# A change to a kernel

A Trainium2 kernel in raw Bass. Each change is traced through the code before it is run; then its result is given, and at the end why.

## The inputs

From the reference program:

~~~python
kernel_name = 'mk_conv_seq_d2_conv_nchw512_101b3e'
~~~

The reference program's inputs, by name, type and shape:

~~~text
x: float32 [8, 512, 32, 32]
L0_conv_gn_w: float32 [512]
L0_conv_gn_b: float32 [512]
L0_conv_qkv_w: float32 [1536, 512]
L0_conv_qkv_b: float32 [1536]
L0_conv_proj_w: float32 [512, 512]
L0_conv_proj_b: float32 [512]
L1_conv_wq: float32 [512, 512]
L1_conv_wk: float32 [512, 512]
L1_conv_wv: float32 [512, 512]
L1_conv_wo: float32 [512, 512]
L1_conv_ln_w: float32 [512]
L1_conv_ln_b: float32 [512]
~~~

## The kernel

This version passes the check below. Parts that the changes do not touch are left out, as marked.

~~~python
from contextlib import ExitStack
from dataclasses import dataclass
import numpy as np
import concourse.bass as bass
from concourse import mybir
ALU = mybir.AluOpType
ACT = mybir.ActivationFunctionType
F32 = mybir.dt.float32
F32R = mybir.dt.float32r
AX_X = mybir.AxisListType.X
P = 128
HALF = 512
BATCH, C, N = 8, 512, 1024
CT = C // P
NT = N // P
HEADS, HD = 8, 64
PAIRS = HEADS // 2
GROUP = C // 32
GN_EPS = 1e-5
ATT_SCALE = HD ** -0.5
class Count:
    def __init__(self, keys, step=1):
        self.value = {k: (n + 1) * step for n, k in enumerate(keys)}
        assert len(self.value) == len(keys)
    def __call__(self, key):
        return self.value[key]
ALL_HEADS, ALL_PAIRS = BATCH * HEADS, BATCH * PAIRS
STEPS = NT
TILES = ALL_HEADS * STEPS
# ... lines 30 to 32 left out
HALF_UNITS = (0, 1)
# ... lines 34 to 41 stand in the diff
    at = {}
    def put(h, s, u, parts=HALF_UNITS):
        at.setdefault((h, s), []).append((u, parts))
# ... lines 45 to 47 left out
    for g in range(ALL_PAIRS):
        a, b, n, b0 = 2 * g, 2 * g + 1, g + 1, g // PAIRS
# ... lines 50 to 58 stand in the diff
        for name, i in (("k", 0), ("k", 1), ("q", 0), ("q", 1), ("v", 0), ("v", 1)):
            at_step, whole = begin[name, i]
# ... lines 61 to 70 left out
UNIT_ORDER = PROLOGUE + [u for h in range(ALL_HEADS) for s in range(STEPS) for u in UNITS.get((h, s), [])] + EPILOGUE
# ... lines 72 to 75 left out
PIECES = list(dict.fromkeys(piece_of(u) for u in UNIT_ORDER if u[0] in "vkqo" and u[0] != "vt"))
W_SLOTS = 2
FRESH = [m for m, piece in enumerate(PIECES) if piece_index(piece) not in map(piece_index, PIECES[:m])]
# ... lines 79 to 84 left out
def max_tile(h, s):
    if s < AHEAD:
        return h, NT - AHEAD + s
# ... lines 88 to 95 stand in the diff
        if e not in last:
            events.append((e, closed))
        last[e] = at
# ... lines 99 to 101 left out
    for h in range(ALL_HEADS):
        for s in range(STEPS):
            block = max_tile(h, s)
            at += 7
            if block:
                take(("m", *block, 0), before(h, s))
# ... lines 108 to 116 stand in the diff
    return events, last
# ... lines 118 to 126 left out
BANK, HAD_BANK = assign_banks()
# ... lines 128 to 133 stand in the diff
    ctx: ExitStack
    programs: dict
# ... lines 136 to 138 left out
def attention_layer(nc, x, w_pieces, bias_half, bias_v, bias_o, gn_wb, x1, consts):
    ident, gmat, s_const = consts
    ctx, places = ExitStack(), ExitStack()
    def sb(name, shape, dt=F32):
        return places.enter_context(nc.sbuf_tensor(name, shape, dt))
    def sem(name):
        return ctx.enter_context(nc.semaphore(name))
    wh = sb("w_high", [P, W_SLOTS, CT * P], F32R)
    wl = sb("w_low", [P, W_SLOTS, CT * P], F32R)
    xs = sb("x_tiles", [P, CT, N])
    hh = sb("h_high", [P, CT, N], F32R)
    hl = sb("h_low", [P, CT, N], F32R)
    k1 = sb("k_high_low", [P, 4, N], F32R)
# ... lines 152 to 163 stand in the diff
    v32 = sb("v_full", [P, HALF])
    mcol = sb("row_max", [P, 2, 2, NT])
# ... lines 166 to 169 left out
    bst = sb("bn_parts", [P, 2, 6])
# ... lines 171 to 178 stand in the diff
    ring, pv = tiles[:, 0:2, :], tiles[:, 2, HALF:N]
    banks = [tiles[:, 2, 0:HALF], tiles[:, 3, 0:HALF], tiles[:, 3, HALF:N]]
# ... lines 181 to 183 left out
    s_unit, s_sc, s_max, s_phu, s_plu = (sem(n) for n in ("s_unit", "s_sc", "s_max", "s_phu", "s_plu"))
    s_ph, s_p32, s_kqh, s_v32, s_vh, s_nd, s_oh, s_hh, s_rawh = (
        sem(n) for n in ("s_ph", "s_p32", "s_kqh", "s_v32", "s_vh", "s_nd", "s_oh", "s_hh", "s_rawh"))
    s_mtop = sem("s_mtop")
    s_mrow = [sem(f"s_mrow{i}") for i in range(2)]
    s_pl, s_mx, s_kql, s_vl, s_x1, s_rec, s_bn, s_mv, s_gst, s_gab, s_h32, s_dset, s_rawl = (
        sem(n) for n in ("s_pl", "s_mx", "s_kql", "s_vl", "s_x1", "s_rec", "s_bn", "s_mv", "s_gst", "s_gab",
                         "s_h32", "s_dset", "s_rawl"))
    s_on, s_ol, s_hl, s_rstd = (sem(n) for n in ("s_on", "s_ol", "s_hl", "s_rstd"))
# ... lines 193 to 202 stand in the diff
    unit = Count(UNIT_ORDER)
    kq = Count([u for u in UNIT_ORDER if u[0] in ("k", "q")])
    vv = Count([u for u in UNIT_ORDER if u[0] == "v"])
    vt = Count([u for u in UNIT_ORDER if u[0] == "vt"])
# ... lines 207 to 214 left out
    xout = Count(list(range(BATCH)), 16)
    def fill_of(u):
# ... lines 217 to 229 stand in the diff
        return (w, 1) if w < EARLY else (EARLY + (w - EARLY) % 2, (w - EARLY) // 2 + 1)
    def tensor(pe, then):
        mm = nc.tensor.matmul
        def max_count(h, i, n):
            return (h * NT + i) * 2 + n + 1
        def fill_free(u):
            w = HAD_BANK[u]
            if w is None:
                return
            if w[0] == "m":
                pe.wait_ge(s_mx, max_count(*w[1:]))
            elif w[0] == "g":
                pe.wait_ge(s_gst, gst((w[1], "mean" if w[2] == 0 else "var")))
            elif w[0] == "v":
                pe.wait_ge(s_v32, vv(w))
            elif w[0] == "vt":
# ... lines 246 to 251 stand in the diff
            i = u[-1]
            fill = fill_of(u)
            m = PIECES.index(piece_of(u))
            slot = m % W_SLOTS
            high, low = (oh, ol) if u[0] == "o" else (hh, hl)
# ... lines 257 to 312 left out
        def take_max(h, i, n):
# ... lines 314 to 321 left out
            mm(max_bank(h, i, n)[:, :], q1[:, q_slot(h), first:first + HALF - 3:4], k1[:, k_slot(h), n * HALF:(n + 1) * HALF],
               start=True, stop=True).then_inc(s_max, 1)
# ... lines 324 to 330 stand in the diff
                pe.wait_ge(s_kql, kq(("q", h // 2, s // 4)))
# ... lines 332 to 342 left out
            for n in range(2):
# ... lines 344 to 352 stand in the diff
            if t % (2 * STEPS) == 0:
# ... lines 354 to 369 stand in the diff
            if t > 1:
# ... lines 371 to 376 left out
            if t > 0:
# ... lines 378 to 383 stand in the diff
            if u == ("v", 0, 0):
                for i in range(4):
                    for n in range(2):
                        take_first_max(i, n)
# ... lines 388 to 394 stand in the diff
        weigh_low(TILES - 2)
        weigh_high(TILES - 1)
        weigh_low(TILES - 1)
        def last_output(t, out):
            m = PIECES.index(("o", BATCH - 1, t))
            slot = m % W_SLOTS
            pe.wait_ge(s_w[slot], 32 * (m // W_SLOTS))
            pe.wait_ge(s_ol, ALL_PAIRS)
            pe.wait_ge(s_oh, ALL_PAIRS)
            for i in range(2):
                cols = slice(i * HALF, (i + 1) * HALF)
                for c in range(CT):
                    w1, w2 = wh[:, slot, c * P:(c + 1) * P], wl[:, slot, c * P:(c + 1) * P]
                    mm(out[:, cols], w1, oh[:, c, cols], start=(c == 0), stop=False)
# ... lines 409 to 415 stand in the diff
            i, use = place_use(w)
# ... lines 417 to 419 left out
            nc.scalar.activation(high, raw, ACT.Copy).then_inc(s_rawh, 1)
        def exps(t):
            r = t % 2
            act.wait_ge(s_sc, t + 1)
# ... lines 424 to 442 stand in the diff
            act.wait_ge(s_unit, unit(u))
            cols = slice(i * HALF, (i + 1) * HALF)
            for a in range(2):
                h = 2 * n + a
                if kind == "q" and h > 2:
                    act.wait_ge(s_sc, (h - 3) * STEPS + 4 * (i + 1))
# ... lines 449 to 453 left out
        def v_full(u):
            p = u[1] % PAIRS
            act.wait_ge(s_unit, unit(u))
            if vv(u) > 1:
                act.wait_ge(s_unit, unit(("vt", *V_BEFORE[u])))
            nc.scalar.activation(v32[:, :], fill_of(u)[:, :], ACT.Identity, bias=bv[:, p:p + 1]).then_inc(s_v32, 1)
# ... lines 460 to 466 stand in the diff
            act.wait_ge(s_gab, b + 1)
            a, c = gs[:, 6, t:t + 1], gs[:, 7, t:t + 1]
            nc.scalar.activation(xs[:, t, :], xs[:, t, :], ACT.Identity, bias=c, scale=a).then_inc(s_h32, 1)
        def normed_high(b, t):
            if b > 0 and t >= 1:
                act.wait_ge(s_unit, unit(("v", PAIRS * b - 1, 1)))
# ... lines 473 to 475 left out
                act.wait_ge(s_h32, h32((b, t)))
# ... lines 477 to 482 stand in the diff
                kq_high(u)
            elif u[0] == "v":
                v_full(u)
            elif u[0] == "vt":
                v_high(u)
# ... lines 488 to 494 stand in the diff
            b = h // HEADS + 1
            if h % HEADS == 5 and b < BATCH and 1 <= s <= 4:
                normed_full(b, s - 1)
            if h % HEADS == 5 and b < BATCH and s >= 5:
# ... lines 499 to 505 stand in the diff
            if h == ALL_HEADS - 2:
# ... lines 507 to 516 left out
            act.wait_ge(s_split[w], 32)
# ... lines 518 to 524 stand in the diff
        def split_low(w):
            raw, high, low = place(w)
            dve.wait_ge(s_rawh, w + 1)
            tt(low, raw, high.bitcast(F32), ALU.subtract).then_inc(s_rawl, 1)
# ... lines 529 to 546 left out
        def p_low(t):
            r = t % 2
# ... lines 549 to 555 stand in the diff
            dve.wait_ge(s_kqh, kq(u))
            cols = slice(i * HALF, (i + 1) * HALF)
            for a in range(2):
# ... lines 559 to 561 left out
                to = q2[0:HD] if kind == "q" else k1[HD:P]
                high = q1[0:HD] if kind == "q" else k1[0:HD]
                last = stt(out=to[:, w, cols], in0=fill[a * HD:(a + 1) * HD, :],
                           scalar=bh[:, bias:bias + 1], in1=high[:, w, cols].bitcast(F32),
                           op0=ALU.add, op1=ALU.subtract)
            last.then_inc(s_kql, 1)
# ... lines 568 to 576 stand in the diff
            tt(to[:, 1, m, :], raw2[:, n // CT, m, :], to[:, 0, m, :].bitcast(F32), ALU.subtract
               ).then_inc(s_raw2l, 1)
        def last_residual(t, out):
            dve.wait_ge(s_unit, unit(("o", BATCH - 1, t, 1)))
# ... lines 581 to 630 left out
        def normed_low(b, t):
            dve.wait_ge(s_hh, bt((b, t)))
            tt(hl[:, t, :], xs[:, t, :], hh[:, t, :].bitcast(F32), ALU.subtract).then_inc(s_hl, 1)
        def o_low(g):
# ... lines 635 to 644 stand in the diff
            block = max_tile(h, s)
            if t > 0:
                behind = before(h, s)
                done = max_tile(*behind)
                if done:
                    reduce_max(*done, 1)
# ... lines 651 to 656 stand in the diff
                for u in UNITS.get(behind, []):
                    unit_low(u)
            if b < BATCH:
# ... lines 660 to 663 left out
                if h % HEADS == 5 and s >= 6:
# ... lines 665 to 674 stand in the diff
                product_low((t - 1) % STEPS)
# ... lines 676 to 703 left out
        for h in range(ALL_HEADS):
# ... lines 705 to 739 stand in the diff
        def load_raw(w):
# ... lines 741 to 763 left out
        def twins(u):
# ... lines 765 to 767 left out
            for a in range(2):
                w = (q_slot if kind == "q" else k_slot)(2 * n + a)
                to, high = (q1[HD:P], q1[0:HD]) if kind == "q" else (k2[0:HD], k1[0:HD])
                sp.dma_start(to[:, w, cols].bitcast(F32), high[:, w, cols].bitcast(F32)).then_inc(s_twin[kind, i], 16)
        def max_to_row(h, i):
            sp.wait_ge(s_mtop, 2 * h + i + 1)
# ... lines 774 to 791 stand in the diff
            if h > 1:
                sp.wait_ge(s_ol, h // 2)
            sp.dma_start(on[a * HD:(a + 1) * HD, :], rrow[a:a + 1, :].broadcast_to([HD, N])).then_inc(s_rb[a], 16)
# ... lines 795 to 801 left out
        def load_residual(b, t):
            if b + 1 < BATCH:
                sp.wait_ge(s_hl, bt((b + 1, t)))
            else:
                sp.wait_ge(s_raw2l, 2 * CT)
            sp.dma_start(xs[:, t, :], x[b, t * P:(t + 1) * P, :]).then_inc(s_xin[t], 16)
# ... lines 808 to 813 left out
        def step(h, s):
# ... lines 815 to 826 left out
                    load_x(1, c)
# ... lines 828 to 838 stand in the diff
                    m = PIECES.index(piece_of(u)) + W_SLOTS
                    if m < len(PIECES):
                        load_piece(m)
                if u[0] == "o" and u[3] == 0 and u[2] > 0:
# ... lines 843 to 851 stand in the diff
            if h == ALL_HEADS - 3 and s == 0:
# ... lines 853 to 876 left out
        max_to_row(0, 0)
# ... lines 878 to 893 stand in the diff
             turned=unit(("vt", ALL_PAIRS - 1, 1)))))
# ... lines 895 to 907 left out
def round_order(i):
# ... lines 909 to 916 stand in the diff
    elif i == 0:
        order = [("qt", b), ("kt", b), ("rows", t), ("xs", a), ("s", b), ("q", a), ("at", b), ("u", b)]
    elif i == 1:
        order = [("k", b), ("t", 0, t), ("qt", b), ("kt", b), ("t", 1, t), ("t", 2, t), ("t", 3, t),
# ... lines 921 to 923 left out
        order = [("q", b), ("t", 0, t), ("t", 1, t), ("id", a), ("k", b), ("t", 2, t), ("t", 3, t), ("e", 3, before),
                 ("qt", b), ("kt", b), ("x", 0, c), ("x", 1, c), ("rows", t), ("x", 2, c), ("x", 3, c), ("xs", a),
                 ("s", b), ("e", 0, c), ("e", 1, c), ("at", b), ("e", 2, c), ("u", b)]
    else:
        order = [("q", b), ("id", a), ("k", b), ("e", 3, before), ("qt", b), ("kt", b), ("x", 0, c), ("x", 1, c),
                 ("x", 2, c), ("x", 3, c), ("xs", a), ("s", b), ("e", 0, c), ("at", b), ("e", 1, c), ("u", b),
                 ("e", 2, c)]
    if i == BATCH:
        order.append(("e", 3, c))
    return [u for u in order if u[-1] is not None]
SPLIT1 = ("qt", "kt", "at", "xs")
# ... lines 935 to 941 stand in the diff
    for u in UNITS1:
        i = until.index(min(until))
        slot[u], last[u] = i, holder[i]
        at += TIME1[u[0]][0]
        free = at + HELD1.get(u, TIME1[u[0]][1])
# ... lines 947 to 951 left out
def top_layer(nc, x1, y, raw4, ln_wb, shapes_only, ident):
    first = FIRST.pop()
    mem, told = first.shared, first.signals
    with first.ctx as ctx:
        def sb(name, shape, dt=F32):
            return ctx.enter_context(nc.sbuf_tensor(name, shape, dt))
        def sem(name):
            return ctx.enter_context(nc.semaphore(name))
# ... lines 960 to 998 left out
        ring = mem["tiles"]
        xtok = [nc.dram_tensor(f"token_major{i}", [N, C], F32).ap() for i in range(4)]
        s_unit, s_load_w = sem("s_unit1"), sem("s_load_w")
# ... lines 1002 to 1006 left out
        a_w, d_w, s_wr, a_wqk, p_wqk, s_lnb = (
            sem(n) for n in ("a_w", "d_w", "s_wr", "a_wqk", "p_wqk", "s_lnb"))
        s_gath = [sem(f"s_gath{r}") for r in range(RT)]
        s_scat = [sem(f"s_scat{r}") for r in range(RT)]
        s_tokd = [sem(f"s_tokd{i}") for i in range(2)]
        s_back = [sem(f"s_back{i}") for i in range(2)]
        s_in = [sem(f"s_x1in{c}") for c in range(CT)]
# ... lines 1014 to 1020 stand in the diff
        ids = Count([(k, b) for b in ALL for k in (0, 1, "whole")])
        ln = Count([(w, k, b) for b in ALL for w in "qk"
                    for k in ("s0", "a0", "s1", "a1", "eps", "w0", "b0", "w1", "b1")])
        sf = Count([(k, b) for b in ALL for k in ("scale", "probe", "zero", "guard", "clip", "max", "neg", "recip",
# ... lines 1025 to 1037 stand in the diff
                    else:
                        pe.wait_ge(told["s_kql"], told["units_read"][0])
                        pe.wait_ge(told["s_vl"], told["units_read"][1])
                else:
                    b = w[-1]
                    if w[0] == "t":
# ... lines 1044 to 1049 stand in the diff
                        pe.wait_ge(d_cnt, cn((("c", NT - 1), b)))
                    elif w[0] == "id":
                        pe.wait_ge(d_id, ids((1, b)))
                    elif w[0] == "x":
                        pe.wait_ge(d_xl, CT * b + w[1] + 1)
                    elif w[0] == "e":
                        pe.wait_ge(d_y, CT * b + w[1] + 1)
                    elif w[0] == "u":
                        pe.wait_ge(a_z, b + 1)
                    elif w[0] in ("q", "k"):
                        pe.wait_ge(d_ln, ln((w[0], "w1", b)))
                    elif w[0] == "s":
                        pe.wait_ge(d_sm, sf(("scale", b)))
                    else:
                        pe.wait_ge(d_lo, lo(w))
                return slot(u)
# ... lines 1066 to 1172 left out
            for i in ROUNDS:
                for u in round_order(i):
# ... lines 1175 to 1185 left out
                    elif kind == "xs":
                        for r in range(RT):
                            pe.wait_ge(s_gath[r], 16 * (b + 1))
# ... lines 1189 to 1194 stand in the diff
                        pe.wait_ge(a_wqk, 1)
# ... lines 1196 to 1213 left out
        def second_scalar(act, last_o_high):
# ... lines 1215 to 1262 left out
            def weights_high(i):
                act.wait_ge(s_wr, 16 * (i + 1))
                act_((wq_row, wk_row)[i][:, 0:CT * C], raw_row, ACT.Copy).then_inc(a_wqk, 1)
            for i in ROUNDS:
                if 0 < i < BATCH:
                    rows_high(i)
# ... lines 1269 to 1280 stand in the diff
                        weighed(u)
                    elif u[0] == "s":
                        exps(u[1])
                    elif u[0] in SPLIT1:
# ... lines 1285 to 1291 stand in the diff
                           at=[flat(a_t[:, i, :, :]) for i in range(2)])
            def guard(b):
                dve.wait_ge(a_sq, NT * (b + 1))
                v.tensor_scalar(impf[:, :], imp[:, 0, :], 0.0, 0.0, ALU.mult, ALU.is_equal).then_inc(d_imp, 1)
# ... lines 1296 to 1299 left out
            def count(b, t):
                src = slot(("rows", b))
                if t == 0:
                    dve.wait_ge(s_unit, unit(("rows", b)))
                mine = imp[:, 1, t:t + 1]
                ones = junk[:, t % 2, :]
                if t > 1:
                    dve.wait_ge(d_cnt, cn((("c", t - 2), b)))
                if t > 0:
                    v.tensor_scalar(ones[:, 0:t * P], src[:, 0:t * P], mine, 0.0, ALU.is_ge, ALU.add,
                                    accum_out=cnt[:, 0, t:t + 1])
                v.tensor_scalar(ones[:, t * P:N], src[:, t * P:N], mine, 0.0, ALU.is_gt, ALU.add,
                                accum_out=cnt[:, 1, t:t + 1])
                v.scalar_tensor_tensor(out=equal[:, t % 2, :], in0=src[:, t * P:(t + 1) * P], scalar=mine,
                                       in1=lower[:, :], op0=ALU.is_equal, op1=ALU.mult,
                                       accum_out=cnt[:, 2, t:t + 1]).then_inc(d_cnt, 1)
# ... lines 1316 to 1412 left out
            def product_low(j):
                src = slot(("w", j, 0))
                dve.wait_ge(s_unit, unit(("w", j, 0)))
# ... lines 1416 to 1426 stand in the diff
            numbers(0)
            last_residual(1, slot(("o", 1, 0)))
# ... lines 1429 to 1524 left out
            def rstd(w, b):
                pool.wait_ge(d_ln, ln((w, "eps", b)))
                nc.gpsimd.tensor_tensor(rs[:, 1, :], rs[:, 0, :], rs[:, 2, :], ALU.pow).then_inc(p_pow, 1)
# ... lines 1528 to 1576 left out
        def load(sp, b):
            for c in range(CT):
                if b > 0:
                    sp.wait_ge(s_unit, unit(("t", CT - 1, b - 1)))
                else:
                    sp.wait_ge(told["s_sc"], (ALL_HEADS - 2) * STEPS)
                sp.wait_ge(*told["stored"](b, c))
                sp.dma_start(x1f[c], x1[b, c * P:(c + 1) * P, :]).then_inc(s_in[c], 16)
        def second_sync_early(sp):
            load(sp, 0)
# ... lines 1587 to 1593 stand in the diff
                    sp.wait_ge(d_y, n - 1)
                else:
                    sp.wait_ge(*told["stored"](BATCH - 1, 2 + n))
# ... lines 1597 to 1605 left out
            def store_tokens(b, i):
                sp.wait_ge(a_tok, CT * b + i + 1)
                if i == 0 and b > 3:
                    for j in range(2):
                        sp.wait_ge(s_back[j], 16 * (b - 3))
                sp.dma_start(xtok[b % 4][2 * i * P:(2 * i + 2) * P, :].rearrange("(a p) c -> p a c", p=P),
                             tok[:, i % 2, :].rearrange("p (a c) -> p a c", a=2)).then_inc(s_tokd[i % 2], 16)
# ... lines 1613 to 1616 left out
            def load_weights(i):
                if i == 0:
                    sp.wait_ge(told["s_on"], ALL_HEADS)
                else:
# ... lines 1621 to 1628 stand in the diff
            store_tokens(0, 3)
# ... lines 1630 to 1692 left out
def make_constants(nc, ctx):
    ident = ctx.enter_context(nc.sbuf_tensor("identity", [P, P], F32))
# ... lines 1695 to 1724 left out
    order = np.arange(P)
# ... lines 1726 to 1750 left out
~~~

## The check

Each version is built for the chip and then run in the instruction-level simulator with its race detector on. The run must end, and the outputs must be finite and agree with the reference within bounds. A version can fail by a data race, a semaphore race, a deadlock, NaN or inf, wrong values, a read of memory that it has not written, or a refusal by the build. The simulator fills memory that was never written with NaN and refuses most reads of bytes that still belong to an earlier tile.

## Change 1, to the kernel above

~~~diff
--- before.py
+++ after.py
@@ -34,8 +34,8 @@
 def begins(k0, k1, q0, q1, v0, v1, vt0, vt1, whole=()):
     begin = {("k", 0): k0, ("k", 1): k1, ("q", 0): q0, ("q", 1): q1, ("v", 0): v0, ("v", 1): v1}
     return {**{u: (s, u in whole) for u, s in begin.items()}, ("vt", 0): vt0, ("vt", 1): vt1}
-PAIR_STEPS = (begins(0, 1, 6, 8, 2, 3, 3, 5, whole=(("k", 0), ("k", 1), ("v", 0), ("q", 1))),
-              begins(1, 3, 5, 8, 10, 12, 12, 14),
+PAIR_STEPS = (begins(0, 1, 6, 8, 2, 3, 3, 5, whole=(("k", 0), ("k", 1), ("v", 0))),
+              begins(2, 4, 6, 8, 10, 12, 12, 14),
               begins(0, 3, 6, 8, 10, 12, 12, 14),
               begins(2, 4, 6, 8, 10, 12, 12, 14))
 def parts_by_step():
@@ -50,9 +50,10 @@
         kind = g % PAIRS
         if kind == 0 and g > 0:
             o = [("o", b0 - 1, t, i) for t in range(CT) for i in range(2)]
-            for s in range(7):
-                put(b, 1 + s, o[s])
-            put(a + 2, 0, o[7])
+            for s in range(6):
+                put(b, 2 + s, o[s])
+            for s in range(2):
+                put(a + 2, s, o[6 + s])
         if n == ALL_PAIRS:
             continue
         begin = PAIR_STEPS[kind]
@@ -88,8 +89,12 @@
     return (h + 1, s - AHEAD) if h + 1 < ALL_HEADS else None
 def before(h, s):
     return (h, s - 1) if s else (h - 1, STEPS - 1)
+def den_half(h, s):
+    if s == 7:
+        return "d", h, 0
+    return ("d", h - 1, 1) if s == 3 and h > 0 else None
 BANKS = 3
-READ_BEHIND = dict(m=8, k=26, q=26, v=12, vt=28, o=26, g=22)
+READ_BEHIND = dict(m=8, k=26, q=26, v=12, vt=28, o=26, g=22, d=16)
 def bank_events():
     events, at, last = [], 0, {}
     def take(e, closed=None):
@@ -108,9 +113,12 @@
             for u, parts in PARTS.get((h, s), []):
                 at += {"g": 1, "vt": 2}.get(u[0], 6 * len(parts))
                 take(u)
-            at += 5
+            at += 3
             if block:
                 take(("m", *block, 1))
+            if den_half(h, s):
+                at += 4
+                take(den_half(h, s))
     for u in EPILOGUE:
         at += 12
         take(u)
@@ -128,6 +136,8 @@
 def q_slot(h):
     return h % 3
 def k_slot(h):
+    return h % 4
+def v_slot(h):
     return h % 4
 @dataclass
 class FirstLayer:
@@ -152,12 +162,12 @@
     k2 = sb("k_high_one", [P, 4, N], F32R)
     q1 = sb("q_high_high", [P, 3, N], F32R)
     q2 = sb("q_low_max", [P, 3, N], F32R)
-    v1 = sb("v_high", [P, 2, NT, 3, HD], F32R)
-    v2 = sb("v_low", [P, 2, NT, 3, HD], F32R)
+    vp = sb("v_parts", [P, 4, NT, 2, HD], F32R)
+    p_full = sb("p_full", [P, 4, N])
     ph = sb("p_high", [P, 2, N], F32R)
     pl = sb("p_low", [P, 2, N], F32R)
-    sb("spare", [P, 2, N])
-    nd = sb("num_den", [P, 2, N])
+    p_sum = sb("p_sum", [P, 2, HALF])
+    nd = sb("numerators", [P, N])
     on = sb("o_normed", [P, N])
     oh = sb("o_high", [P, PAIRS, N], F32R)
     ol = sb("o_low", [P, PAIRS, N], F32R)
@@ -171,8 +181,8 @@
     mv = sb("mean_var", [P, CT, 2])
     carry = sb("carry", [P, 1])
     gs = sb("gn_small", [P, 9, CT])
-    dcol = sb("den_columns", [P, 2, NT])
     rcol = sb("rec_columns", [P, 2, NT])
+    ones = sb("ones", [P, CT])
     rrow = nc.dram_tensor("rec_rows", [2, N], F32).ap()
     w_split = nc.dram_tensor("w_split", [4 * PAIRS, 2, P, CT * P], F32).ap()
     tiles = ctx.enter_context(nc.psum_tensor("tiles", [P, 4, N], F32))
@@ -193,10 +203,12 @@
     s_raw = [sem(f"s_raw{i}") for i in range(EARLY + 2)]
     s_split = [sem(f"s_split{i}") for i in range(EARLY + 2)]
     s_pset, s_f32 = sem("s_pset"), sem("s_f32")
+    s_fold, s_den, s_ndl = (sem(n) for n in ("s_fold", "s_den", "s_ndl"))
+    s_acc = [sem(f"s_acc{i}") for i in range(2)]
     s_raw2, s_raw2h, s_raw2l = sem("s_prod_raw"), sem("s_prod_high"), sem("s_prod_low")
     s_w = [sem(f"s_w{i}") for i in range(W_SLOTS)]
     s_twin = {(kind, i): sem(f"s_twin_{kind}{i}") for kind in "kq" for i in range(2)}
-    s_dcol, s_rrow, s_rb = ([sem(f"{n}{a}") for a in range(2)] for n in ("s_dcol", "s_rrow", "s_rb"))
+    s_rrow, s_rb = ([sem(f"{n}{a}") for a in range(2)] for n in ("s_rrow", "s_rb"))
     s_xin = [sem(f"s_xin{i}") for i in range(CT)]
     s_xout = [sem(f"s_xout{i}") for i in range(CT)]
     s_par = sem("s_par")
@@ -217,13 +229,22 @@
         return banks[BANK[u]]
     def max_bank(h, i, n):
         return banks[BANK["m", h, i, n]]
+    def rows_of(a):
+        return slice(a * HD, (a + 1) * HD)
+    LAST = 2 * ALL_HEADS - 1
+    fold = Count([(j, n) for j in range(LAST) for n in ("b", "d0", "d1")] +
+                 [(LAST, n) for n in ("b", "c0", "c1", "d0", "d1")])
+    def sums_of(j):
+        return p_sum[:, j % 2, :].rearrange("p (c m) -> p m c", c=4)
+    def block_of(slot, n):
+        return p_full[:, slot, n * HALF:(n + 1) * HALF].rearrange("p (m c) -> p m c", c=4)
     h32 = Count([(0, 0)] + [(b, t) for b in range(1, BATCH) for t in range(CT)])
     def place(w):
         if w < W_SLOTS:
             return on[:, w * HALF:(w + 1) * HALF], wh[:, w, :], wl[:, w, :]
         if w < EARLY:
             a, cols = (w - W_SLOTS) // 2, slice((w % 2) * HALF, (w % 2 + 1) * HALF)
-            return nd[:, a, cols], ph[:, a, cols], pl[:, a, cols]
+            return p_full[:, a, cols], ph[:, a, cols], pl[:, a, cols]
         i = (w - EARLY) % 2
         return (xs[:, 2 * i, 0:HALF], xs[:, 2 * i, HALF:N].bitcast(F32R), xs[:, 2 * i + 1, 0:HALF].bitcast(F32R))
     def place_use(w):
@@ -246,6 +267,8 @@
                 pe.wait_ge(s_vl, vt(w))
             elif w[0] == "o":
                 pe.wait_ge(s_x1, oo(w))
+            elif w[0] == "d":
+                pe.wait_ge(s_rec, 2 * w[1] + w[2] + 1)
             else:
                 pe.wait_ge(s_kql, kq(w))
         def project(u, parts):
@@ -324,7 +347,7 @@
         def scores(h, s):
             t, wk, wq = h * STEPS + s, k_slot(h), q_slot(h)
             if t > 1:
-                pe.wait_ge(s_pl, t - 1)
+                pe.wait_ge(s_p32, t - 1)
             else:
                 pe.wait_ge(s_mx, 2 * (NT - AHEAD))
             if h % 2 == 0 and s % 4 == 0:
@@ -344,9 +367,8 @@
                 last = mm(out[:, n * HALF:(n + 1) * HALF], k2[0:HD + 1, wk, keys[n]], q2[0:HD + 1, wq, queries],
                           start=False, stop=True)
             last.then_inc(s_sc, 1)
-        def weights_of(v, t, n):
-            h, j = t // STEPS, 2 * (t % 4) + n
-            return v[:, (h // 2) % 2, j, h % 2:h % 2 + 2, :].rearrange("p a d -> p (a d)")
+        def weights_of(t, n):
+            return vp[:, v_slot(t // STEPS), 2 * (t % 4) + n, :, :].rearrange("p a d -> p (a d)")
         def weigh_high(t):
             if t % 4 == 0 and t > 0:
                 pe.wait_ge(s_nd, t // 4)
@@ -354,16 +376,20 @@
                 pe.wait_ge(s_vl, vt(("vt", t // (2 * STEPS), 1)))
             pe.wait_ge(s_ph, t + 1)
             for n in range(2):
-                p = ph[:, t % 2, n * HALF:(n + 1) * HALF]
-                mm(pv[:, :], weights_of(v1, t, n), p, start=(t % 4 == 0 and n == 0), stop=False)
-                last = mm(pv[:, :], weights_of(v2, t, n), p, start=False, stop=False)
+                last = mm(pv[:, :], weights_of(t, n), ph[:, t % 2, n * HALF:(n + 1) * HALF],
+                          start=(t % 4 == 0 and n == 0), stop=False)
             last.then_inc(s_phu, 1)
         def weigh_low(t):
             pe.wait_ge(s_pl, t + 1)
             for n in range(2):
-                last = mm(pv[:, :], weights_of(v1, t, n), pl[:, t % 2, n * HALF:(n + 1) * HALF],
+                last = mm(pv[:, :], weights_of(t, n), pl[:, t % 2, n * HALF:(n + 1) * HALF],
                           start=False, stop=(t % 4 == 3 and n == 1))
             last.then_inc(s_plu, 1)
+        def denominators(j, out):
+            pe.wait_ge(s_fold, fold((j, "d1")))
+            for c in range(4):
+                last = mm(out[:, c * CT:(c + 1) * CT], p_sum[:, j % 2, c * P:(c + 1) * P], ones[:, :], start=True, stop=True)
+            last.then_inc(s_den, 1)
         def step(h, s):
             t = h * STEPS + s
             block = max_tile(h, s)
@@ -378,6 +404,10 @@
                 weigh_high(t - 1)
             if block:
                 take_max(*block, 1)
+            d = den_half(h, s)
+            if d:
+                fill_free(d)
+                denominators(2 * d[1] + d[2], banks[BANK[d]][:, :])
         pe.wait_ge(s_const, 5)
         for u in PROLOGUE:
             unit_work(u)
@@ -388,7 +418,7 @@
             if u == ("v", 0, 1):
                 for n in range(2):
                     take_first_max(4, n)
-        pe.wait_ge(s_pset, 3)
+        pe.wait_ge(s_pset, 2)
         for h in range(ALL_HEADS):
             for s in range(STEPS):
                 step(h, s)
@@ -409,7 +439,7 @@
                     mm(out[:, cols], w1, ol[:, c, cols], start=False, stop=False)
                     last = mm(out[:, cols], w2, oh[:, c, cols], start=False, stop=(c == CT - 1))
                 last.then_inc(s_unit, 1)
-        then(pe, last_output)
+        then(pe, last_output, denominators)
     def scalar(act, then):
         def split_high(w):
             raw, high, _ = place(w)
@@ -424,19 +454,26 @@
             if t > 1:
                 act.wait_ge(s_phu, t - 1)
             nc.scalar.activation(ph[:, r, :], ring[:, r, :], ACT.Exp, scale=ATT_SCALE).then_inc(s_ph, 1)
-            nc.scalar.activation(ring[:, r, :], ring[:, r, :], ACT.Exp, scale=ATT_SCALE).then_inc(s_p32, 1)
+            j = t // 4 - 1
+            if j >= 0:
+                if t % 2 == 0:
+                    act.wait_ge(s_acc[t % 4 // 2], 16 * (j + 1))
+                else:
+                    act.wait_ge(s_fold, fold((j, "b" if t % 4 == 1 else "d1")))
+            nc.scalar.activation(p_full[:, t % 4, :], ring[:, r, :], ACT.Exp, scale=ATT_SCALE).then_inc(s_p32, 1)
         def product_high(n):
             to, m = (wv_p, wo_p)[n // CT], n % CT
             if n == 0:
                 act.wait_ge(s_unit, unit(last_unit(("v", ALL_PAIRS - 1))))
             act.wait_ge(s_raw2, 16 * (n // CT + 1))
             nc.scalar.activation(to[:, 0, m, :], raw2[:, n // CT, m, :], ACT.Copy).then_inc(s_raw2h, 1)
-        def numer_denom(t):
-            h, i = t // STEPS, (t % STEPS) // 4
-            act.wait_ge(s_plu, t + 1)
+        def parts_low(j):
+            h, i = j // 2, j % 2
+            act.wait_ge(s_plu, 4 * j + 4)
             if i == 0 and h > 1:
                 act.wait_ge(s_on, h - 1)
-            nc.scalar.activation(nd[:, h % 2, i * HALF:(i + 1) * HALF], pv[:, :], ACT.Copy).then_inc(s_nd, 1)
+            nc.scalar.activation(nd[rows_of(h % 2), i * HALF:(i + 1) * HALF], pv[HD:P, :], ACT.Copy
+                                 ).then_inc(s_ndl, 1)
         def kq_high(u):
             kind, n, i = u
             fill = fill_of(u)
@@ -460,7 +497,10 @@
         def v_high(u):
             n, i = u[1], u[2]
             act.wait_ge(s_unit, unit(u))
-            nc.scalar.activation(v1[:, n % 2, 4 * i:4 * i + 4, 0:3:2, :],
+            if n > 1:
+                act.wait_ge(s_plu, (2 * n - 2) * STEPS)
+            heads = slice(v_slot(2 * n), v_slot(2 * n) + 2)
+            nc.scalar.activation(vp[:, heads, 4 * i:4 * i + 4, 0, :].rearrange("p a j d -> p j a d"),
                                  fill_of(u)[:, :].rearrange("p (j a d) -> p j a d", j=4, a=2),
                                  ACT.Copy).then_inc(s_vh, 1)
         def normed_full(b, t):
@@ -477,6 +517,8 @@
             nc.scalar.activation(hh[:, t, :], xs[:, t, :], ACT.Copy).then_inc(s_hh, 1)
         def o_high(g):
             act.wait_ge(s_on, 2 * g + 2)
+            if g % PAIRS == 0 and g > 0:
+                act.wait_ge(s_unit, unit(("o", g // PAIRS - 1, CT - 1, 1)))
             nc.scalar.activation(oh[:, g % PAIRS, :], on[:, :], ACT.Copy).then_inc(s_oh, 1)
         def unit_high(u):
             if u[0] in ("k", "q"):
@@ -488,7 +530,7 @@
         def step(h, s):
             t = h * STEPS + s
             if t % 4 == 1 and t > 1:
-                numer_denom(t - 2)
+                parts_low(t // 4 - 1)
             exps(t)
             for u in UNITS.get((h, s), []):
                 unit_high(u)
@@ -499,7 +541,7 @@
                 normed_high(b, s - 5)
             if h % HEADS == 6 and b < BATCH and s == 0:
                 normed_high(b, CT - 1)
-            if h % 2 == 0 and h > 0 and s == 7:
+            if h % 2 == 1 and h > 1 and s == 0:
                 o_high(h // 2 - 1)
             if t + EARLY < len(FRESH):
                 split_high(t + EARLY)
@@ -518,7 +560,7 @@
         for h in range(ALL_HEADS):
             for s in range(STEPS):
                 step(h, s)
-        numer_denom(TILES - 1)
+        parts_low(2 * ALL_HEADS - 1)
         then(act, lambda: o_high(ALL_PAIRS - 1))
     def vector(dve, then):
         stt, tt = nc.vector.scalar_tensor_tensor, nc.vector.tensor_tensor
@@ -549,7 +591,12 @@
             dve.wait_ge(s_p32, t + 1)
             if t > 1:
                 dve.wait_ge(s_plu, t - 1)
-            tt(pl[:, r, :], ring[:, r, :], ph[:, r, :].bitcast(F32), ALU.subtract).then_inc(s_pl, 1)
+            tt(pl[:, r, :], p_full[:, t % 4, :], ph[:, r, :].bitcast(F32), ALU.subtract).then_inc(s_pl, 1)
+        def add_parts(j):
+            h, i = j // 2, j % 2
+            dve.wait_ge(s_ndl, j + 1)
+            to = nd[rows_of(h % 2), i * HALF:(i + 1) * HALF]
+            tt(to, pv[0:HD, :], to, ALU.add).then_inc(s_nd, 1)
         def kq_low(u):
             kind, n, i = u
             fill = fill_of(u)
@@ -568,9 +615,10 @@
         def v_low(u):
             n, i = u[1], u[2]
             dve.wait_ge(s_vh, vt(u))
-            js = slice(4 * i, 4 * i + 4)
-            tt(v2[:, n % 2, js, 0:3:2, :], fill_of(u)[:, :].rearrange("p (j a d) -> p j a d", j=4, a=2),
-               v1[:, n % 2, js, 0:3:2, :].bitcast(F32), ALU.subtract).then_inc(s_vl, 1)
+            js, heads = slice(4 * i, 4 * i + 4), slice(v_slot(2 * n), v_slot(2 * n) + 2)
+            high, low = (vp[:, heads, js, e, :].rearrange("p a j d -> p j a d") for e in range(2))
+            tt(low, fill_of(u)[:, :].rearrange("p (j a d) -> p j a d", j=4, a=2), high.bitcast(F32), ALU.subtract
+               ).then_inc(s_vl, 1)
         def product_low(n):
             to, m = (wv_p, wo_p)[n // CT], n % CT
             dve.wait_ge(s_raw2h, n + 1)
@@ -635,10 +683,12 @@
             dve.wait_ge(s_on, 2 * g + 2)
             dve.wait_ge(s_oh, g + 1)
             tt(ol[:, g % PAIRS, :], on[:, :], oh[:, g % PAIRS, :].bitcast(F32), ALU.subtract).then_inc(s_ol, 1)
-        def reciprocal(h):
-            a = h % 2
-            dve.wait_ge(s_dcol[a], 16 * (h // 2 + 1))
-            nc.vector.reciprocal(rcol[:, a, :], dcol[:, a, :]).then_inc(s_rec, 1)
+        def reciprocal(j, den):
+            h, i = j // 2, j % 2
+            dve.wait_ge(s_den, j + 1)
+            if i == 0 and h > 1:
+                dve.wait_ge(s_rrow[h % 2], 16 * (h // 2))
+            nc.vector.reciprocal(rcol[:, h % 2, 4 * i:4 * i + 4], den[:, 0:4 * CT:CT]).then_inc(s_rec, 1)
         def step(h, s):
             t = h * STEPS + s
             b = h // HEADS + 1
@@ -651,6 +701,10 @@
                     if done[1] % 4 == 3:
                         top_of_halves(done[0], done[1] // 4)
                 p_low(t - 1)
+            if t % 4 == 1 and t > 1:
+                add_parts(t // 4 - 1)
+            if t % 4 == 0 and t > 4:
+                reciprocal(t // 4 - 2, banks[BANK[den_half(*behind)]])
             if block:
                 reduce_max(*block, 0)
             if t > 0:
@@ -665,10 +719,8 @@
                     normed_low(b, s - 6)
                 if h % HEADS == 6 and s < 2:
                     normed_low(b, s + 2)
-            if h % 2 == 1 and h > 1 and s == 0:
+            if h % 2 == 1 and h > 1 and s == 1:
                 o_low(h // 2 - 1)
-            if h > 0 and s == 3:
-                reciprocal(h - 1)
             if t > 0 and t - 1 + EARLY < len(FRESH):
                 split_low(t - 1 + EARLY)
             if t - 1 >= (ALL_HEADS - 2) * STEPS and t - 1 < (ALL_HEADS - 1) * STEPS:
@@ -705,35 +757,72 @@
             for s in range(STEPS):
                 step(h, s)
         p_low(TILES - 1)
-        reciprocal(ALL_HEADS - 1)
-        then(dve, lambda: o_low(ALL_PAIRS - 1), last_residual)
+        add_parts(2 * ALL_HEADS - 1)
+        then(dve, lambda out: reciprocal(2 * ALL_HEADS - 1, out), lambda: o_low(ALL_PAIRS - 1), last_residual)
     def gpsimd(pool, then):
+        add = nc.gpsimd.tensor_tensor
+        def add_early(j):
+            pool.wait_ge(s_pl, 4 * j + 2)
+            nc.gpsimd.dma_start(p_full[:, 1, :], p_full[:, 0, :], accum_op=ALU.add).then_inc(s_acc[0], 16)
+        def add_late(j):
+            pool.wait_ge(s_pl, 4 * j + 4)
+            nc.gpsimd.dma_start(p_full[:, 3, :], p_full[:, 2, :], accum_op=ALU.add).then_inc(s_acc[1], 16)
+        def fold_early(j):
+            pool.wait_ge(s_acc[0], 16 * (j + 1))
+            if j > 1:
+                pool.wait_ge(s_den, j - 1)
+            add(sums_of(j), block_of(1, 0), block_of(1, 1), ALU.add).then_inc(s_fold, 1)
+        def fold_late(j):
+            pool.wait_ge(s_acc[1], 16 * (j + 1))
+            pool.wait_ge(s_fold, fold((j, "b")))
+            add(sums_of(j), sums_of(j), block_of(3, 0), ALU.add).then_inc(s_fold, 1)
+            pool.wait_ge(s_fold, fold((j, "d0")))
+            add(sums_of(j), sums_of(j), block_of(3, 1), ALU.add).then_inc(s_fold, 1)
+        def fold_last(j, slot, names, behind):
+            pool.wait_ge(s_p32, 4 * j + slot + 1)
+            for n in range(2):
+                pool.wait_ge(s_fold, fold((j, behind)))
+                add(sums_of(j), sums_of(j), block_of(slot, n), ALU.add).then_inc(s_fold, 1)
+                behind = names[n]
         def normalise(h):
             a = h % 2
-            rows = slice(a * HD, (a + 1) * HD)
+            rows = rows_of(a)
             pool.wait_ge(s_rb[a], 16 * (h // 2 + 1))
             pool.wait_ge(s_nd, 2 * h + 2)
-            if a == 1:
-                pool.wait_ge(s_rstd, min((h + 3) // HEADS + 1, BATCH))
-            nc.gpsimd.tensor_tensor(on[rows, :], nd[rows, a, :], on[rows, :], ALU.mult).then_inc(s_on, 1)
+            nc.gpsimd.tensor_tensor(on[rows, :], nd[rows, :], on[rows, :], ALU.mult).then_inc(s_on, 1)
         def rstd(b):
             pool.wait_ge(s_gst, gst((b, "var")))
-            if b > 0:
-                pool.wait_ge(s_on, HEADS * (b - 1) + 4)
             nc.gpsimd.tensor_tensor(gs[:, 5, :], gs[:, 4, :], gs[:, 0, :], ALU.pow).then_inc(s_rstd, 1)
-        nc.gpsimd.memset(v1[:, :, :, 1, :].bitcast(F32), 1.0).then_inc(s_pset, 1)
+        nc.gpsimd.memset(ones[:, :], 1.0).then_inc(s_pset, 1)
         pool.wait_ge(s_pset, 1)
-        nc.gpsimd.memset(v2[:, :, :, 1, :].bitcast(F32), 0.0).then_inc(s_pset, 1)
+        nc.gpsimd.memset(k2[HD:HD + 1, :, :].bitcast(F32), -1.0).then_inc(s_pset, 1)
         pool.wait_ge(s_pset, 2)
-        nc.gpsimd.memset(k2[HD:HD + 1, :, :].bitcast(F32), -1.0).then_inc(s_pset, 1)
-        pool.wait_ge(s_pset, 3)
         pool.wait_ge(s_dset, 1)
         rstd(0)
-        for h in range(1, ALL_HEADS):
+        pool.wait_ge(s_rstd, 1)
+        for h in range(ALL_HEADS):
             b = h // HEADS + 1
-            if h % HEADS == 5 and b < BATCH:
-                rstd(b)
-            normalise(h - 1)
+            for i in range(2):
+                j = 2 * h + i
+                add_early(j)
+                if j > 0:
+                    pool.wait_ge(s_fold, fold((j - 1, "d1")))
+                if h % HEADS == 4 and i == 1 and b < BATCH:
+                    rstd(b)
+                    pool.wait_ge(s_rstd, b + 1)
+                if h % 2 == 0 and h > 0:
+                    normalise(h - 2 + i)
+                    pool.wait_ge(s_on, h - 1 + i)
+                fold_early(j)
+                if j < LAST:
+                    add_late(j)
+                    fold_late(j)
+        fold_last(LAST, 2, ("c0", "c1"), "b")
+        pool.wait_ge(s_fold, fold((LAST, "c1")))
+        normalise(ALL_HEADS - 2)
+        pool.wait_ge(s_on, ALL_HEADS - 1)
+        fold_last(LAST, 3, ("d0", "d1"), "c1")
+        pool.wait_ge(s_fold, fold((LAST, "d1")))
         normalise(ALL_HEADS - 1)
         then(pool)
     def sync(sp, early, then, raw4):
@@ -774,18 +863,13 @@
             row = q2[HD:HD + 1, q_slot(h), i * HALF:(i + 1) * HALF].bitcast(F32)
             sp.dma_start(row.rearrange("o (p k) -> o p k", p=P), mtop[:, h % 2, 4 * i:4 * i + 4].bitcast(F32)
                          ).then_inc(s_mrow[i], 16)
-        def den_to_columns(h):
-            a = h % 2
-            row = (1 - a) * HD
-            sp.wait_ge(s_nd, 2 * h + 2)
-            sp.dma_start(dcol[:, a, :], nd[row:row + 1, a, :].rearrange("o (p k) -> o p k", p=P)
-                         ).then_inc(s_dcol[a], 16)
         def rec_to_row(h):
             a = h % 2
-            sp.wait_ge(s_rec, h + 1)
+            sp.wait_ge(s_rec, 2 * h + 2)
             if h > 1:
                 sp.wait_ge(s_rb[a], 16 * (h // 2))
-            sp.dma_start(rrow[a:a + 1, :].rearrange("o (p k) -> p (o k)", p=P), rcol[:, a, :]).then_inc(s_rrow[a], 16)
+            sp.dma_start(rrow[a, :].rearrange("(i p k) -> p i k", i=2, p=P),
+                         rcol[:, a, :].rearrange("p (i k) -> p i k", i=2)).then_inc(s_rrow[a], 16)
         def rec_to_rows(h):
             a = h % 2
             sp.wait_ge(s_rrow[a], 16 * (h // 2 + 1))
@@ -828,11 +912,9 @@
             if block and block[1] % 4 == 3:
                 max_to_row(block[0], block[1] // 4)
             if h > 0:
-                if s == 2:
-                    den_to_columns(h - 1)
-                if s == 4:
+                if s == 5:
                     rec_to_row(h - 1)
-                if s == 5:
+                if s == 6:
                     rec_to_rows(h - 1)
             for u in here:
                 if u[0] in ("v", "k", "q", "o") and u[-1] == 1:
@@ -843,9 +925,9 @@
                     store(u[1], u[2] - 1)
                 if u[0] == "o" and u[3] == 1 and u[2] > 0:
                     after_store(u[1], u[2] - 1)
-            if h >= HEADS and h % HEADS == 2 and s == 2:
+            if h >= HEADS and h % HEADS == 2 and s == 3:
                 store(h // HEADS - 1, CT - 1)
-            if h >= HEADS and h % HEADS == 2 and s == 3:
+            if h >= HEADS and h % HEADS == 2 and s == 4:
                 after_store(h // HEADS - 1, CT - 1)
             if h == ALL_HEADS - 2 and s == 1:
                 early(sp)
@@ -878,16 +960,14 @@
         for h in range(ALL_HEADS):
             for s in range(STEPS):
                 step(h, s)
-        den_to_columns(ALL_HEADS - 1)
-        rec_to_row(ALL_HEADS - 1)
-        then(sp, lambda: rec_to_rows(ALL_HEADS - 1), lambda t: load_residual(BATCH - 1, t),
+        then(sp, lambda: rec_to_row(ALL_HEADS - 1), lambda: rec_to_rows(ALL_HEADS - 1), lambda t: load_residual(BATCH - 1, t),
              lambda t: load_piece(PIECES.index(("o", BATCH - 1, t)) + W_SLOTS), lambda t: store(BATCH - 1, t))
     def tokens_before(b, c):
         return s_xout[c], xout(b)
     FIRST.append(FirstLayer(
         ctx, dict(tensor=tensor, scalar=scalar, vector=vector, gpsimd=gpsimd, sync=sync),
         dict(tiles=tiles, wv_p=wv_p, wo_p=wo_p),
-        dict(s_sc=s_sc, s_pl=s_pl, s_plu=s_plu, s_mx=s_mx, s_nd=s_nd, s_kql=s_kql, s_vl=s_vl, s_ol=s_ol,
+        dict(s_sc=s_sc, s_pl=s_pl, s_p32=s_p32, s_rec=s_rec, s_plu=s_plu, s_mx=s_mx, s_nd=s_nd, s_kql=s_kql, s_vl=s_vl, s_ol=s_ol,
              s_oh=s_oh, s_on=s_on, s_x1=s_x1, s_unit=s_unit, s_mrow=s_mrow, s_raw2l=s_raw2l, s_raw2h=s_raw2h,
              stored=tokens_before, residual_done=lambda t: oo(("o", BATCH - 1, t, 1)),
              units_read=(kq(("q", ALL_PAIRS - 1, 1)), vt(("vt", ALL_PAIRS - 1, 1))),
@@ -909,8 +989,8 @@
     t, a, b, c = batches_of(i)
     before = batch(i - 2)
     if i == -2:
-        order = [("t", 0, t), ("t", 1, t), ("w", 0, t), ("t", 2, t), ("t", 3, t), ("w", 1, t), ("rows", t),
-                 ("t", 0, t + 1), ("t", 1, t + 1), ("o", 0, t), ("o", 1, t), ("t", 2, t + 1), ("t", 3, t + 1)]
+        order = [("t", 0, t), ("t", 1, t), ("d", 127, t), ("w", 0, t), ("t", 2, t), ("t", 3, t), ("w", 1, t), ("rows", t),
+                 ("t", 0, t + 1), ("t", 1, t + 1), ("t", 2, t + 1), ("t", 3, t + 1), ("o", 0, t), ("o", 1, t)]
     elif i == -1:
         order = [("id", a), ("o", 2, a), ("rows", t), ("o", 3, a), ("xs", a), ("q", a), ("t", 0, t + 1),
                  ("t", 1, t + 1), ("k", a), ("id", t), ("t", 2, t + 1), ("t", 3, t + 1)]
@@ -935,7 +1015,7 @@
 UNITS1 = [u for i in ROUNDS for u in round_order(i)]
 SLOTS1 = 4
 TIME1 = dict(q=(5.4, 6), k=(5.4, 6), w=(5.4, 2.5), o=(5.4, 2), e=(5.4, 2.5), s=(2.9, 2), u=(2.6, 1.3), t=(0.9, 2.7), x=(0.9, 4),
-             rows=(0.9, 32), id=(0.9, 6), qt=(0.9, 2.5), kt=(0.9, 2.5), xs=(0.9, 2.5), at=(0.4, 1.5))
+             d=(0.5, 2), rows=(0.9, 32), id=(0.9, 6), qt=(0.9, 2.5), kt=(0.9, 2.5), xs=(0.9, 2.5), at=(0.4, 1.5))
 HELD1 = {("rows", 0): 11, ("rows", 1): 19, ("o", 0, 0): 9, ("o", 1, 0): 4, ("o", 3, 0): 4, ("id", 1): 4}
 def tile_slots():
     until, holder, slot, last, at, copied = [1, 2, 3, 0], [None] * SLOTS1, {}, {}, 0, 0
@@ -1014,7 +1094,7 @@
         s_again = [sem(f"s_again{i}") for i in range(2)]
         s_out = [sem(f"s_yout{i}") for i in range(2)]
         ALL = range(BATCH)
-        unit = Count([u for u in UNITS1 if u[0] != "o"])
+        unit = Count([u for u in UNITS1 if u[0] not in "od"])
         hi = lo = Count([u for u in UNITS1 if u[0] in SPLIT1])
         im = Count([(k, b) for b in ALL for k in ("probe", "zero", "guard")])
         cn = Count([(k, b) for b in ALL for k in [("c", t) for t in range(NT)] + ["s1", "s2"]])
@@ -1025,13 +1105,13 @@
                                                    "norm0", "norm1")])
         def slot(u):
             return ring[:, SLOT1[u], :]
-        def second_tensor(pe, last_output):
+        def second_tensor(pe, last_output, last_denominators):
             mm, tr = nc.tensor.matmul, nc.tensor.transpose
             def free(u):
                 w = HOLDER1[u]
                 if w is None:
                     if SLOT1[u] < 2:
-                        pe.wait_ge(told["s_pl"], TILES)
+                        pe.wait_ge(told["s_p32"], TILES)
                     elif SLOT1[u] == 2:
                         pe.wait_ge(told["s_mx"], 2 * NT * ALL_HEADS)
                         pe.wait_ge(told["s_nd"], 2 * ALL_HEADS)
@@ -1044,6 +1124,8 @@
                         pe.wait_ge(a_sq, NT * b + 2 * w[1] + 2)
                     elif w[0] == "w":
                         pe.wait_ge(d_w, w[1] + 1)
+                    elif w[0] == "d":
+                        pe.wait_ge(told["s_rec"], w[1] + 1)
                     elif w[0] == "o":
                         pe.wait_ge(told["s_x1"], told["residual_done"](w[1]))
                     elif w[0] == "rows":
@@ -1189,6 +1271,8 @@
                         to_channels(u, xsel)
                     elif kind == "w":
                         product(u)
+                    elif kind == "d":
+                        last_denominators(u[1], free(u))
                     elif kind == "o":
                         last_output(u[1], free(u))
                     elif kind == "q":
@@ -1269,12 +1353,12 @@
                 for u in round_order(i):
                     if u[0] == "t":
                         tokens(u)
+                        if u[1:] == (1, 1):
+                            last_o_high()
                         if u[1:] in ((1, 1), (3, 1)):
                             weights_high(u[1] // 2)
                     elif u[0] == "w":
                         product_high(u[1])
-                        if u[1] == 1:
-                            last_o_high()
                     elif u[0] == "x":
                         turned_back(u)
                     elif u[0] == "u":
@@ -1285,7 +1369,7 @@
                         high(u)
                         if u == ("xs", 0):
                             rows_high(0)
-        def second_vector(dve, last_o_low, last_residual):
+        def second_vector(dve, last_reciprocal, last_o_low, last_residual):
             v = nc.vector
             part_of = dict(xs=[flat(xsp[:, i, :, :]) for i in range(2)],
                            qt=[flat(q_t[:, i, :, :]) for i in range(2)], kt=[flat(k_t[:, i, :, :]) for i in range(2)],
@@ -1416,11 +1500,14 @@
                 dve.wait_ge(a_w, j + 1)
                 v.tensor_tensor(ww_row[1][:, j * N:(j + 1) * N], src, ww_row[0][:, j * N:(j + 1) * N].bitcast(F32),
                                 ALU.subtract).then_inc(d_w, 1)
+            last_reciprocal(slot(("d", 127, 0)))
             product_low(0)
             guard(0)
             product_low(1)
+            for t in range(3):
+                count(0, t)
             last_o_low()
-            for t in range(NT):
+            for t in range(3, NT):
                 count(0, t)
             choose(0)
             last_residual(0, slot(("o", 0, 0)))
@@ -1587,7 +1674,7 @@
             sp.wait_ge(told["s_unit"], told["turned"])
             sp.dma_start(ranks[:, :], shapes_only[:, 0:TOP]).then_inc(s_load_w, 16)
             sp.dma_start(lower[:, :], shapes_only[:, TOP:TOP + P]).then_inc(s_load_w, 16)
-        def second_sync(sp, last_reciprocals, last_load, last_piece, last_store):
+        def second_sync(sp, last_reciprocals, last_spread, last_load, last_piece, last_store):
             def load_again(b, c):
                 n = CT * b + c
                 if n > 1:
@@ -1621,8 +1708,9 @@
                     sp.wait_ge(p_wqk, 1)
                 sp.dma_start(raw_row, raw4[2 + i].rearrange("p m o -> p (m o)")).then_inc(s_wr, 16)
             store_tokens(0, 0)
+            store_tokens(0, 1)
             last_reciprocals()
-            store_tokens(0, 1)
+            last_spread()
             load(sp, 1)
             store_tokens(0, 2)
             load_weights(0)
~~~

### Trace

1. Hunks in order.
 - `begins`, `PAIR_STEPS`: unit start steps; `o` units move to (b,2..7) and (a+2,0..1).
 - `den_half`, `READ_BEHIND`, `bank_events`: a new `d` user of the three PSUM banks.
 - `v_slot`; buffers: `vp` replaces `v1`/`v2`; `p_full`, `p_sum`, `ones` are new; `nd` halves; `spare` and `dcol` go.
 - Semaphores `s_fold`, `s_den`, `s_ndl`, `s_acc`; `s_dcol` goes. `place` stages early weights in `p_full`.
 - PE: `scores` waits `s_p32`; one matmul per half in `weigh_high`; `denominators`; `s_pset` 2.
 - ACT: `exps` fills `p_full`; `parts_low`, `v_high`, `o_high`.
 - DVE: `p_low`, `add_parts`, `v_low`, `reciprocal(j, den)`, `o_low` timing, the tail.
 - Pool: accumulating DMAs, folds, `normalise`, `rstd`.
 - SP: `den_to_columns` goes; `rec_to_row` waits `2 * h + 2`.
 - Second layer: a `d` unit, `last_reciprocal`, reordered counts and SP calls.

2. Space. Removed bytes per partition: v1 12288, v2 12288, spare 8192, old nd 8192, dcol 64, total 41024. Added: vp 16384, p_full 16384, p_sum 4096, nd 4096, ones 16, total 40976. The sum falls by 48 bytes.

3. Does `exps` overwrite a `p_full` slot still in use? At t=4, j=0, it waits `s_acc[0]` 16, so the DMA that reads slot 0 has landed. At t=5 it waits fold (0,"b"), the last read of slot 1. At t=6 it waits `s_acc[1]` 16; at t=7 fold (0,"d1"). `add_early(0)` waits `s_pl` 2, so `p_low(0)` and `p_low(1)` have read slots 0 and 1 before the accumulate changes slot 1. At t=508, j=126, the same counts hold. The slots are guarded. The Trainium skill on DMA engines says an accumulating DMA beside another access of its bytes needs a semaphore wait; here `s_pl`, `s_acc` and `s_fold` supply it, with one semaphore per in-flight DMA.

4. Early staging in `p_full[:, 0..1]`: `split_low` reads it before `exps(0)` writes. The printed `act.wait_ge(s_split[w], 32)` stands before the step loop; its surrounding loop is left out, so only its apparent role can be noted.

5. Numerators. `weights_of` gives 64 high columns and then 64 low ones, so pv[0:64] and pv[64:128] are the two parts. `parts_low(j)` copies pv[HD:P] to `nd`, and `add_parts(j)` adds pv[0:HD] after `s_ndl` j+1; one PSUM input and one SBUF input are legal on VectorE. `weigh_high` at t=4(j+1) waits `s_nd` j+1, so pv is not restarted early. `nd` reuse waits `s_on` h-1, which is normalise(h-2).

6. Is `vp` overwritten while in use? `v_high` for n=2 waits `s_plu` 16, so heads 0 and 1, t=0..15, are weighed. That line closes it.

7. Denominator layout. `p_sum` position c*128+m holds query 4m+c of the half; out[m, c*CT] is its sum; `den[:, 0:4*CT:CT]` picks columns 0, 4, 8, 12 into rcol[m, 4i+c]. `rec_to_row` writes i*512+p*4+k. These agree.

8. `p_sum` reuse: `fold_early(j)` waits `s_den` j-1, meaning denominators(j-2). PE issues denominators(J) at t=4J+7: J=0 at (0,7), J=1 at (1,3). For j=2 that is t=7, ahead of the need at t≈10. No cycle there. `normalise(1)` at pool j=5 needs SP (2,6), whose `s_rec` 4 comes from reciprocal(3) at t=20; that is also early enough.

9. Is every denominators(J) matched by a reciprocal? PE: `den_half(h, 7)` gives J=2h for h=0..63; `s == 3 and h > 0` gives J=2(h-1)+1 for h=1..63. So the loop issues J=0..126, with 126 at (63,7), t=511. The `d` unit of the second layer issues 127.
 DVE: `if t % 4 == 0 and t > 4: reciprocal(t // 4 - 2, ...)`. First trip t=8: j=0, behind (0,7), `("d",0,0)`. Middle t=256: j=62, behind (31,7), `("d",31,0)`. Last t=508: j=125, behind (63,3), `("d",62,1)`. The next trip would be t=512, but TILES is 512 and the last t is 511.

10. Is j=126 taken elsewhere? The code after the DVE loop is `p_low(TILES - 1)`, `add_parts(2 * ALL_HEADS - 1)`, `then(dve, lambda out: reciprocal(2 * ALL_HEADS - 1, out), ...)`. The lambda names j=127 only, and `second_vector` calls it once: `last_reciprocal(slot(("d", 127, 0)))`. The left-out DVE lines are unchanged by the diff, so they carry no call of the new two-argument `reciprocal`. The removed `reciprocal(ALL_HEADS - 1)` was one tail call covering a whole head; a head now needs two, and only its second half has one.

11. The count. `s_rec` is incremented by `reciprocal` alone, once a call: 126 times for j=0..125 and once for j=127, so it ends at 127. Waiters: `rec_to_row(63)` waits `s_rec` 2*63+2=128. In the second layer, `free` after holder `d` waits `told["s_rec"]`, w[1]+1=128. Neither can be met.

12. Following it: SP's `last_reciprocals()` stops at `rec_to_row(63)`, so `rec_to_rows(63)` never runs and `s_rb[1]` stays at 16*31. Pool's `normalise(63)` needs 16*(63//2+1)=512 and stops. `s_on` stays at 63, so `o_high(31)` (needs 64) and `o_low(31)` stop, and `last_output` never gets `s_ol` 32. No later instruction on DVE supplies the missing increment. The reciprocals for queries 0..511 of head 63 would also be stale, but that is never reached.

13. Remaining places. `o_high(g)` at head 2g+3 waits the previous batch's last `o` unit, placed at (2g+2,1): closed. `rstd(b)` moves to head 4, i=1; the `g` unit positions are left out. The second layer's tensors share addresses with the first's freed ones, and their allocation is left out; `load_weights(0)` still waits `s_on` 64, which follows all reads of `nd` and `p_sum`.

14. Weighing. The slots, numerators, layout and pool order hold on the printed lines. The missing reciprocal(126) leaves `s_rec` one short of 128 on every schedule, so SP, Pool and then PE and DVE wait for ever at the junction of the layers. An overlay race in unseen lines is only possible; the hang is certain. The forecast is a deadlock.

Verdict before the run: it deadlocks (chance of passing: 4 in 100).

### Result

The version deadlocked.

~~~text
DeadlockException: Deadlock detected!
simulate(): machine quiescent with 25 timeline(s) still parked — deadlock:
  core 0 I-13459: parked on SemWait { wait: SyncWait { sync_type: semaphore, id: 123, ant_name: Some("s_rec"), wait_mode: sem_ge_imm, wait_value: Some(128), wait_reg: None }, receive_overhead_ns: 29 }
  core 0 I-20426: parked on SemWait { wait: SyncWait { sync_type: semaphore, id: 178, ant_name: Some("s_unit1"), wait_mode: sem_ge_imm, wait_value: Some(5), wait_reg: None }, receive_overhead_ns: 4 }
  core 0 I-26637: parked on SemWait { wait: SyncWait { sync_type: semaphore, id: 181, ant_name: Some("a_sq"), wait_mode: sem_ge_imm, wait_value: Some(8), wait_reg: None }, receive_overhead_ns: 7 }
[cut]
~~~

## Trying a fix

Steps 9 to 11 found it: I-13459 waits for `s_rec` 128, but without `reciprocal(126)` the count ends at 127. The call belongs before `add_parts(127)`. Slot 3 of the next layer then needs an `s_rec` wait too, since `("d", 63, 0)` may occupy its banks.

~~~diff
--- before.py
+++ after.py
@@ -758,4 +758,5 @@
                 step(h, s)
         p_low(TILES - 1)
+        reciprocal(2 * ALL_HEADS - 2, banks[BANK[den_half(ALL_HEADS - 1, STEPS - 1)]])
         add_parts(2 * ALL_HEADS - 1)
         then(dve, lambda out: reciprocal(2 * ALL_HEADS - 1, out), lambda: o_low(ALL_PAIRS - 1), last_residual)
@@ -1117,4 +1118,5 @@
                         pe.wait_ge(told["s_nd"], 2 * ALL_HEADS)
                     else:
+                        pe.wait_ge(told["s_rec"], 2 * ALL_HEADS - 1)
                         pe.wait_ge(told["s_kql"], told["units_read"][0])
                         pe.wait_ge(told["s_vl"], told["units_read"][1])
~~~

The added call brings `s_rec` to 127 before the handover and `last_reciprocal` brings it to 128. PE has issued `denominators(126)` before the new slot 3 wait, so no cycle arises. Slot 2 is covered by `s_nd` 128, which follows the reciprocal on DVE. No buffer or semaphore is added. The left-out allocation of the second layer could still hide a race, but the printed counts favour a pass. Chance of passing: 82 in 100.

The patched version passed the check.

The run confirms that the missing call was the whole deadlock; it was not repeated on a chip. The call cures the fault. The slot 3 wait is added order: "then needs an `s_rec` wait too" claims more than is shown, since the bank of `("d", 63, 0)` rests on the left-out `assign_banks`. With it, PE's first write to slot 3 waits for `reciprocal(126)`; whether that write needed the wait is left open by the printed lines.

## Why change 1 failed

The rule comes from the code: `s_rec` rises once a call, and each half of a head needs its own call, so a loop that trails PE leaves its last halves to the tail. Before the change, `reciprocal` served a whole head, and one tail call `reciprocal(ALL_HEADS - 1)` covered what the loop left. A chip would hang too, since the increment is absent from the program (not run).

The trace in hindsight. Steps 9 to 11 decided it and hold. Step 12's route through `s_on` is not how PE, ACT and DVE stopped: PE had not finished `("t", 3, 0)`, which comes before `last_output` on PE and before `o_high(31)` on ACT, and `guard(0)`, likely the waiter for `a_sq` 8, comes before `o_low(31)` on DVE. The wait of step 11 behind the `d` unit fits better. The Pool stop in step 12 (`s_on` at 63, `s_rb[1]` at 496 against 512) agrees with the code but is not in the part of the message shown. Steps 4 and 13 left `split_low` ahead of `exps(0)`, the `g` units and the second layer's addresses to lines not printed; the patched version keeps them unchanged and passed, so the simulator raised nothing there, which says nothing of a chip. The trace named no second fault, and did not ask whether slot 3 is written before the last reciprocal of the loop's denominators has read its bank.

To carry over. When work that trails its producer by a fixed number of steps is split into parts or moved, list which indices the loop and the tail each cover and compare the total number of increments with the largest wait value.
